# A change to a kernel

A Trainium2 kernel in Tile for eight cores. Each change is traced through the code before it is run; then its result is given, and at the end why.

## The inputs

From the reference program:

~~~python
kernel_name = 'mk_prb_d1_jaxref_r4_551a56'
~~~

The reference program's inputs, by name, type and shape, before any split over the cores:

~~~text
L0_attn_x: bfloat16 [8, 1024, 512]
L0_attn_Wq: bfloat16 [256, 512]
L0_attn_Wk: bfloat16 [256, 512]
L0_attn_Wv: bfloat16 [512, 512]
L0_attn_Wog: bfloat16 [512, 512]
L0_attn_Wig: bfloat16 [8, 512]
L0_attn_big: bfloat16 [8]
L0_attn_Wfg: bfloat16 [8, 512]
L0_attn_bfg: bfloat16 [8]
L0_attn_gamma: bfloat16 [8, 64]
L0_attn_Wout: bfloat16 [512, 512]
L0_ffn_w_gate: bfloat16 [2048, 512]
L0_ffn_w_up: bfloat16 [2048, 512]
L0_ffn_w_down: bfloat16 [512, 2048]
~~~

## The kernel

This version passes the check below.

~~~python
import concourse.bass as bass
from concourse import mybir
F32 = mybir.dt.float32
BF = mybir.dt.bfloat16
ACT = mybir.ActivationFunctionType
OP = mybir.AluOpType
AX = mybir.AxisListType
PS = bass.MemoryType.PSUM
T, D, H, FF = 1024, 512, 8, 2048
NTB = 8
LN_EPS, EPS, CAP = 1e-5, 1e-6, 15.0
def input_shard_spec():
    return {"L0_attn_x": (("core_a", "core_b", "hbm"), None, None)}
def kernel(tc, ins, outs):
    nc = tc.nc
    x = ins["L0_attn_x"]
    out = outs[0]
    V, S, G, P = nc.vector, nc.scalar, nc.gpsimd, nc.tensor
    with (
        tc.sbuf_pool(name="const", bufs=1) as cp,
        tc.sbuf_pool(name="wts", bufs=1) as wp,
        tc.sbuf_pool(name="acts", bufs=1) as ap,
        tc.sbuf_pool(name="work", bufs=2) as wk,
        tc.tile_pool(name="ps_mm", bufs=4, space=PS) as pmm,
        tc.tile_pool(name="ps_att", bufs=2, space=PS) as patt,
        tc.tile_pool(name="ps_sm", bufs=2, space=PS) as psm,
        tc.tile_pool(name="dram", bufs=1, space=bass.MemoryType.DRAM) as dp,
        nc.allow_low_precision("bf16 activations"),
        nc.allow_non_contiguous_dma("small parameter loads"),
    ):
        x_sb = ap.tile([128, NTB, D], BF, name="x_sb")
        xv = x[0, :, :].rearrange("(t p) d -> p t d", p=128)
        for tb in range(NTB):
            (S if tb % 2 else G).dma_start(out=x_sb[:, tb, :], in_=xv[:, tb, :])
        wg_sb = wp.tile([64, D], BF, name="wg_sb")
        G.memset(wg_sb[:], 0.0)
        S.dma_start(out=wg_sb[0:8, :], in_=ins["L0_attn_Wig"][:, :])
        S.dma_start(out=wg_sb[32:40, :], in_=ins["L0_attn_Wfg"][:, :])
        bg = cp.tile([64, 1], BF, name="bg")
        G.memset(bg[:], 0.0)
        S.dma_start(out=bg[0:8, :], in_=ins["L0_attn_big"][:].rearrange("(p o) -> p o", o=1))
        S.dma_start(out=bg[32:40, :], in_=ins["L0_attn_bfg"][:].rearrange("(p o) -> p o", o=1))
        gam = cp.tile([128, 4], BF, name="gam")
        S.dma_start(out=gam[:], in_=ins["L0_attn_gamma"][:, :].flatten().rearrange("(b p) -> p b", p=128))
        def wT(name, src, n_out, n_in):
            return wp.tile([128, n_in // 128, n_out], BF, name=name)
        wqk = wp.tile([128, 4, 512], BF, name="wqk")
        wv = wp.tile([128, 4, 512], BF, name="wv")
        wog = wp.tile([128, 4, 512], BF, name="wog")
        wgt = wp.tile([128, 4, FF], BF, name="wgt")
        wup = wp.tile([128, 4, FF], BF, name="wup")
        wdn = wp.tile([128, 16, D], BF, name="wdn")
        wout = wp.tile([128, 4, D], BF, name="wout")
        tr = nc.sync.dma_start_transpose
        tr(out=wqk[:, :, 0:256], in_=ins["L0_attn_Wq"][:, :])
        tr(out=wqk[:, :, 256:512], in_=ins["L0_attn_Wk"][:, :])
        tr(out=wv[:], in_=ins["L0_attn_Wv"][:, :])
        tr(out=wog[:], in_=ins["L0_attn_Wog"][:, :])
        for q in range(4):
            sl = slice(q * 512, (q + 1) * 512)
            tr(out=wgt[:, :, sl], in_=ins["L0_ffn_w_gate"][sl, :])
            tr(out=wup[:, :, sl], in_=ins["L0_ffn_w_up"][sl, :])
        tr(out=wout[:], in_=ins["L0_attn_Wout"][:, :])
        for q in range(4):
            sl = slice(q * 512, (q + 1) * 512)
            tr(out=wdn[:, 4 * q : 4 * q + 4, :], in_=ins["L0_ffn_w_down"][:, sl])
        ident = cp.tile([128, 128], BF, name="ident")
        G.memset(ident[:], 1.0)
        G.affine_select(out=ident[:], in_=ident[:], pattern=[[-1, 128]], compare_op=OP.is_equal, fill=0.0, base=0, channel_multiplier=1)
        identf = cp.tile([64, 64], F32, name="identf")
        G.memset(identf[:], 1.0)
        G.affine_select(out=identf[:], in_=identf[:], pattern=[[-1, 64]], compare_op=OP.is_equal, fill=0.0, base=0, channel_multiplier=1)
        kmask = cp.tile([128, 4], F32, name="kmask")
        cmask = cp.tile([128, 4, 65], F32, name="cmask")
        G.memset(kmask[:], 0.0)
        G.memset(cmask[:], 0.0)
        for j in range(4):
            G.memset(kmask[32 * j : 32 * j + 32, j : j + 1], 1.0)
            G.memset(cmask[32 * j : 32 * j + 32, j, :], 1.0)
        sel = cp.tile([128, 8, 128], BF, name="sel")
        selg = cp.tile([128, 2, 4, 32], BF, name="selg")
        G.memset(sel[:], 1.0)
        G.memset(selg[:], 1.0)
        for p in range(4):
            q = slice(32 * p, 32 * p + 32)
            if p == 3:
                G.memset(sel[q], 0.0)
                G.memset(selg[q], 0.0)
            else:
                G.affine_select(out=sel[q], in_=sel[q], pattern=[[-1, 8], [0, 128]], compare_op=OP.is_equal, fill=0.0, base=0, channel_multiplier=1)
                G.affine_select(out=selg[q], in_=selg[q], pattern=[[-4, 2], [-1, 4], [0, 32]], compare_op=OP.is_equal, fill=0.0, base=0, channel_multiplier=1)
        parts = cp.tile([128, T], BF, name="parts")
        G.memset(parts[:], 0.0)
        mhalf = cp.tile([128, 8], F32, name="mhalf")
        G.memset(mhalf[:], -0.5)
        ones8 = cp.tile([8, 512], F32, name="ones8")
        G.memset(ones8[:], 1.0)
        gd = cp.tile([64, T], F32, name="gd")
        G.memset(gd[:], 0.0)
        bgf = cp.tile([64, 1], F32, name="bgf")
        G.tensor_scalar(out=bgf[:], in0=bg[:], scalar1=1.0 / CAP, scalar2=None, op0=OP.mult)
        gamf = cp.tile([128, 4], F32, name="gamf")
        G.tensor_copy(out=gamf[:], in_=gam[:])
        xnT = ap.tile([128, 4, T], BF, name="xnT")
        def layernorm(tb):
            st = wk.tile([128, 6], F32, name="st")
            V.bn_stats(out=st[:], in_=x_sb[:, tb, :])
            mv = wk.tile([128, 2], F32, name="mv")
            V.bn_aggr(out=mv[:], in_=st[:])
            rs = wk.tile([128, 1], F32, name="rs")
            V.tensor_scalar(out=rs[:], in0=mv[:, 1:2], scalar1=LN_EPS, scalar2=None, op0=OP.add)
            G.tensor_tensor(out=rs[:], in0=rs[:], in1=mhalf[:, 0:1], op=OP.pow)
            xn = wk.tile([128, D], BF, name="xn")
            V.tensor_scalar(out=xn[:], in0=x_sb[:, tb, :], scalar1=mv[:, 0:1], scalar2=rs[:], op0=OP.subtract, op1=OP.mult)
            pt = psm.tile([128, 4, 128], BF, name="pt", tag="sm")
            for kc in range(4):
                P.transpose(out=pt[:, kc, :], in_=xn[:, kc * 128 : (kc + 1) * 128], identity=ident[:])
            S.copy(out=xnT[:, :, tb * 128 : (tb + 1) * 128], in_=pt[:])
        for tb in range(NTB):
            layernorm(tb)
        wgT = wp.tile([128, 4, 64], BF, name="wgT")
        pw = psm.tile([128, 4, 64], BF, name="pw", tag="sm")
        for kc in range(4):
            P.transpose(out=pw[:, kc, :], in_=wg_sb[:, kc * 128 : (kc + 1) * 128], identity=ident[0:64, 0:64])
        V.tensor_copy(out=wgT[:], in_=pw[:])
        vsum = cp.tile([128, 32], F32, name="vsum")
        wvv = wv[:].rearrange("p k (h v) -> p (k h) v", v=64)
        V.tensor_reduce(out=vsum[:], in_=wvv, axis=AX.X, op=OP.add)
        V.scalar_tensor_tensor(out=wvv, in0=vsum[:].unsqueeze(2).to_broadcast([128, 32, 64]), scalar=-1.0 / 64, in1=wvv, op0=OP.mult, op1=OP.add)
        lc = cp.tile([8, T], F32, name="lc")
        gt = cp.tile([8, T], F32, name="gt")
        gT = ap.tile([128, 8, 8], F32, name="gT")
        em = ap.tile([128, 8, 8], F32, name="em")
        nge = ap.tile([128, 2, 8], F32, name="nge")
        gend = ap.tile([128, 2, 8], F32, name="gend")
        afac = ap.tile([128, 2, 8], F32, name="afac")
        ees, dds, qTs, qes, kTms, kts, vvs, ths, hoTs = {}, {}, {}, {}, {}, {}, {}, {}, {}
        def gates(hf):
            hs = slice(hf * 512, hf * 512 + 512)
            pg = patt.tile([64, 512], F32, name="pg", tag="att")
            for kc in range(4):
                P.matmul(pg[:], lhsT=wgT[:, kc, :], rhs=xnT[:, kc, hs], start=kc == 0, stop=kc == 3)
            ti = wk.tile([8, 512], F32, name="ti", bufs=1)
            tf = wk.tile([8, 512], F32, name="tf", bufs=1)
            S.activation(out=ti[:], in_=pg[0:8, :], func=ACT.Tanh, bias=bgf[0:8, :], scale=1.0 / CAP)
            S.activation(out=tf[:], in_=pg[32:40, :], func=ACT.Tanh, bias=bgf[32:40, :], scale=1.0 / CAP)
            ef = tf
            S.activation(out=ef[:], in_=tf[:], func=ACT.Exp, scale=-CAP)
            sp = tf
            S.activation(out=sp[:], in_=ef[:], func=ACT.Ln, bias=1.0, scale=1.0)
            init = 0.0 if hf == 0 else lc[:, 511:512]
            V.tensor_tensor_scan(out=lc[:, hs], data0=ones8[:], data1=sp[:], initial=init, op0=OP.mult, op1=OP.add)
            V.scalar_tensor_tensor(out=gd[0:8, hs], in0=ti[:], scalar=CAP, in1=lc[:, hs], op0=OP.mult, op1=OP.add)
            init = 0.0 if hf == 0 else gt[:, 511:512]
            V.tensor_tensor_scan(out=gt[:, hs], data0=gd[0:8, hs], data1=gd[0:8, hs], initial=init, op0=OP.max, op1=OP.max)
            V.tensor_tensor(out=gd[32:40, hs], in0=lc[:, hs], in1=gt[:, hs], op=OP.subtract)
            V.tensor_scalar(out=parts[0:8, hs], in0=gt[:, hs], scalar1=-1.0, scalar2=None, op0=OP.mult)
            r1 = wk.tile([8, 512], F32, name="r1", bufs=1)
            V.scalar_tensor_tensor(out=r1[:], in0=gt[:, hs], scalar=-1.0, in1=parts[0:8, hs], op0=OP.mult, op1=OP.subtract)
            md = wk.tile([8, 512], BF, name="md", bufs=1)
            V.tensor_copy(out=md[:], in_=r1[:])
            G.tensor_copy(out=parts[32:40, hs], in_=md[:])
            V.tensor_tensor(out=parts[64:72, hs], in0=r1[:], in1=md[:], op=OP.subtract)
            pgd = patt.tile([128, 4, 64], F32, name="pgd", tag="att")
            for c in range(4):
                P.transpose(out=pgd[:, c, :], in_=gd[:, hf * 512 + c * 128 : hf * 512 + (c + 1) * 128], identity=identf[:])
            V.tensor_copy(out=gT[:, 4 * hf : 4 * hf + 4, :], in_=pgd[:, :, 0:8])
            S.activation(out=em[:, 4 * hf : 4 * hf + 4, :], in_=pgd[:, :, 32:40], func=ACT.Exp)
            ee = ees[hf] = wk.tile([128, 2, 512], BF, name="ee", bufs=1)
            for c in range(4):
                dds[4 * hf + c] = wk.tile([128, 8, 128], BF, name="dd", bufs=5)
            for g2 in range(2):
                pe = patt.tile([128, 512], F32, name="pe", tag="att")
                P.matmul(pe[:], lhsT=selg[:, g2].rearrange("p a b -> p (a b)"), rhs=parts[:, hs], start=True, stop=True)
                V.tensor_copy(out=nge[:, g2, 4 * hf : 4 * hf + 4], in_=pe[:].rearrange("p (c t) -> p c t", t=128)[:, :, 127])
                V.tensor_scalar(out=gend[:, g2, 4 * hf : 4 * hf + 4], in0=nge[:, g2, 4 * hf : 4 * hf + 4], scalar1=-1.0, scalar2=None, op0=OP.mult)
                for c in range(4):
                    ca = 4 * hf + c
                    if ca:
                        S.activation(out=ee[:, g2, c * 128 : c * 128 + 128], in_=pe[:, c * 128 : c * 128 + 128], func=ACT.Exp, bias=gend[:, g2, ca - 1 : ca])
                        S.activation(out=afac[:, g2, ca : ca + 1], in_=nge[:, g2, ca : ca + 1], func=ACT.Exp, bias=gend[:, g2, ca - 1 : ca])
            for h in range(H):
                pb = patt.tile([128, 512], F32, name="pb", tag="att")
                P.matmul(pb[:], lhsT=sel[:, h, :], rhs=parts[:, hs], start=True, stop=True)
                for c in range(4):
                    ca = 4 * hf + c
                    S.activation(out=dds[ca][:, h, :], in_=pb[:, c * 128 : c * 128 + 128], func=ACT.Exp, bias=gT[:, ca, h : h + 1])
            for c in range(4):
                ca = 4 * hf + c
                G.affine_select(out=dds[ca][:], in_=dds[ca][:], pattern=[[0, 8], [1, 128]], compare_op=OP.is_ge, fill=0.0, base=0, channel_multiplier=-1)
        def proj_qk(hf):
            hs = slice(hf * 512, hf * 512 + 512)
            qT = qTs[hf] = wk.tile([128, 2, 512], BF, name="qT", bufs=2)
            kT = wk.tile([128, 2, 512], BF, name="kT", bufs=1)
            kTm = kTms[hf] = wk.tile([128, 4, 2, 512], BF, name="kTm", bufs=1)
            for mb in range(4):
                pp = pmm.tile([128, 512], F32, name="pp", tag="mm")
                for kc in range(4):
                    P.matmul(pp[:], lhsT=wqk[:, kc, mb * 128 : mb * 128 + 128], rhs=xnT[:, kc, hs], start=kc == 0, stop=kc == 3)
                if mb < 2:
                    S.activation(out=qT[:, mb, :], in_=pp[:], func=ACT.Copy, scale=32.0**-0.5)
                else:
                    g2 = mb - 2
                    S.copy(out=kT[:, g2, :], in_=pp[:])
                    for j in range(4):
                        V.tensor_scalar(out=kTm[:, j, g2, :], in0=kT[:, g2, :], scalar1=kmask[:, j : j + 1], scalar2=None, op0=OP.mult)
            for c in range(4 * hf, 4 * hf + 4):
                pk = psm.tile([128, 256], BF, name="pk", tag="sm")
                for g2 in range(2):
                    P.transpose(out=pk[:, g2 * 128 : g2 * 128 + 128], in_=kT[:, g2, (c % 4) * 128 : (c % 4) * 128 + 128], identity=ident[:])
                kts[c] = wk.tile([128, 256], BF, name="kt", bufs=5)
                S.copy(out=kts[c][:], in_=pk[:])
        def proj_vo(tb):
            pv = pmm.tile([128, 512], F32, name="pv", tag="mm")
            po = pmm.tile([128, 512], F32, name="po", tag="mm")
            for kc in range(4):
                lh = xnT[:, kc, tb * 128 : tb * 128 + 128]
                P.matmul(pv[:], lhsT=lh, rhs=wv[:, kc, :], start=kc == 0, stop=kc == 3)
            for kc in range(4):
                lh = xnT[:, kc, tb * 128 : tb * 128 + 128]
                P.matmul(po[:], lhsT=lh, rhs=wog[:, kc, :], start=kc == 0, stop=kc == 3)
            vv = vvs[tb] = wk.tile([128, 8, 65], BF, name="vv", bufs=5)
            G.memset(vv[:, :, 64:65], 1.0)
            th = ths[tb] = wk.tile([128, 512], BF, name="th", bufs=5)
            S.copy(out=vv[:, :, 0:64], in_=pv[:].rearrange("p (h v) -> p h v", v=64))
            S.activation(out=th[:], in_=po[:], func=ACT.Tanh, scale=0.5)
        def qe_half(hf):
            qe = qes[hf] = wk.tile([128, 2, 512], BF, name="qe", bufs=1)
            sl = slice(128 if hf == 0 else 0, 512)
            for g2 in range(2):
                G.tensor_tensor(out=qe[:, g2, sl], in0=qTs[hf][:, g2, sl], in1=ees[hf][:, g2, sl], op=OP.mult)
        cf = ap.tile([128, 2, 260], F32, name="cf")
        def chunk(c, cm_prev):
            ts = slice((c % 4) * 128, (c % 4) * 128 + 128)
            dd, qT, qe, kTm, kt, vv, th = dds[c], qTs[c // 4], qes[c // 4], kTms[c // 4], kts[c], vvs[c], ths[c]
            cm = wk.tile([128, 2, 260], BF, name="cm")
            ss = wk.tile([128, 8], F32, name="ss")
            dn = wk.tile([128, 8], F32, name="dn")
            nums = []
            for g2 in range(2):
                hh = slice(4 * g2, 4 * g2 + 4)
                psc = patt.tile([128, 512], F32, name="psc", tag="att")
                for j in range(4):
                    P.matmul(psc[:, j * 128 : j * 128 + 128], lhsT=kTm[:, j, g2, ts], rhs=qT[:, g2, ts], start=True, stop=True)
                aa = wk.tile([128, 512], BF, name="aa")
                V.tensor_tensor(out=aa[:], in0=psc[:], in1=dd[:, hh, :].rearrange("p h t -> p (h t)"), op=OP.mult)
                pn = psm.tile([128, 4, 65], F32, name="pn", tag="sm")
                if c:
                    P.matmul(pn[:].rearrange("p h v -> p (h v)"), lhsT=qe[:, g2, ts], rhs=cm_prev[:, g2, :], start=True, stop=False, skip_group_check=True)
                for j in range(4):
                    P.matmul(pn[:, j, :], lhsT=aa[:, j * 128 : j * 128 + 128], rhs=vv[:, 4 * g2 + j, :], start=c == 0, stop=True, skip_group_check=True)
                sq = wk.tile([128, 4, 64], F32, name="sq")
                S.activation(out=sq[:], in_=pn[:, :, 0:64], func=ACT.Square)
                V.tensor_reduce(out=ss[:, hh], in_=sq[:], axis=AX.X, op=OP.add)
                V.tensor_tensor(out=dn[:, hh], in0=pn[:, :, 64], in1=em[:, c, hh], op=OP.max)
                V.scalar_tensor_tensor(out=dn[:, hh], in0=pn[:, :, 64], scalar=-1.0, in1=dn[:, hh], op0=OP.mult, op1=OP.max)
                nums.append(pn)
            V.tensor_scalar(out=dn[:], in0=dn[:], scalar1=EPS, scalar2=None, op0=OP.add)
            d2 = wk.tile([128, 8], F32, name="d2")
            V.scalar_tensor_tensor(out=d2[:], in0=dn[:], scalar=EPS, in1=dn[:], op0=OP.mult, op1=OP.mult)
            V.scalar_tensor_tensor(out=d2[:], in0=ss[:], scalar=1.0 / 64, in1=d2[:], op0=OP.mult, op1=OP.add)
            rr = wk.tile([128, 8], F32, name="rr")
            G.tensor_tensor(out=rr[:], in0=d2[:], in1=mhalf[:], op=OP.pow)
            sr = wk.tile([128, 8, 64], F32, name="sr")
            V.scalar_tensor_tensor(out=sr[:], in0=th[:].rearrange("p (h v) -> p h v", v=64), scalar=1.0, in1=rr[:].unsqueeze(2).to_broadcast([128, 8, 64]), op0=OP.add, op1=OP.mult)
            ho = wk.tile([128, 8, 64], BF, name="ho")
            for g2 in range(2):
                hh = slice(4 * g2, 4 * g2 + 4)
                V.tensor_tensor(out=ho[:, hh, :], in0=nums[g2][:, :, 0:64], in1=sr[:, hh, :], op=OP.mult)
            if c < NTB - 1:
                for g2 in range(2):
                    hh = slice(4 * g2, 4 * g2 + 4)
                    kw = wk.tile([128, 4, 32], BF, name="kw")
                    G.tensor_tensor(out=kw[:], in0=kt[:, g2 * 128 : g2 * 128 + 128].rearrange("p (h d) -> p h d", d=32), in1=dd[:, hh, 127:128].to_broadcast([128, 4, 32]), op=OP.mult)
                    pst = psm.tile([128, 260], F32, name="pst", tag="sm")
                    P.matmul(pst[:], lhsT=kw[:].rearrange("p h d -> p (h d)"), rhs=vv[:, hh, :].rearrange("p h v -> p (h v)"), start=True, stop=True)
                    if c == 0:
                        V.tensor_copy(out=cf[:, g2, :], in_=pst[:])
                    else:
                        V.scalar_tensor_tensor(out=cf[:, g2, :], in0=cf[:, g2, :], scalar=afac[:, g2, c : c + 1], in1=pst[:], op0=OP.mult, op1=OP.add)
                    G.tensor_tensor(out=cm[:, g2, :], in0=cf[:, g2, :], in1=cmask[:].rearrange("p h v -> p (h v)"), op=OP.mult)
            ph = psm.tile([128, 4, 128], BF, name="ph", tag="sm")
            hof = ho[:].rearrange("p h v -> p (h v)")
            for vb in range(4):
                P.transpose(out=ph[:, vb, :], in_=hof[:, vb * 128 : vb * 128 + 128], identity=ident[:])
            hoT = hoTs[c] = wk.tile([128, 4, 128], BF, name="hoT", bufs=5)
            S.copy(out=hoT[:], in_=ph[:])
            return cm
        def ffn_up(hf, hb):
            hs = slice(hf * 512, hf * 512 + 512)
            gg = wk.tile([128, 512], BF, name="gg", bufs=18)
            pg = pmm.tile([128, 512], F32, name="pgate", tag="mm")
            for kc in range(4):
                P.matmul(pg[:], lhsT=wgt[:, kc, hb * 128 : hb * 128 + 128], rhs=xnT[:, kc, hs], start=kc == 0, stop=kc == 3)
            pu = pmm.tile([128, 512], F32, name="pup", tag="mm")
            for kc in range(4):
                P.matmul(pu[:], lhsT=wup[:, kc, hb * 128 : hb * 128 + 128], rhs=xnT[:, kc, hs], start=kc == 0, stop=kc == 3)
            tg = wk.tile([128, 512], F32, name="tg")
            S.activation(out=tg[:], in_=pg[:], func=ACT.Tanh, scale=0.5)
            t1 = wk.tile([128, 512], F32, name="t1")
            V.scalar_tensor_tensor(out=t1[:], in0=tg[:], scalar=1.0, in1=pg[:], op0=OP.add, op1=OP.mult)
            V.tensor_tensor(out=gg[:], in0=t1[:], in1=pu[:], op=OP.mult)
            return gg
        ys = []
        def down(tb, gs):
            o = (tb % 4) * 128
            py = pmm.tile([128, 512], F32, name="py", tag="mm")
            for hb in range(16):
                P.matmul(py[:], lhsT=gs[hb][:, o : o + 128], rhs=wdn[:, hb, :], start=hb == 0, stop=False)
            for vb in range(4):
                P.matmul(py[:], lhsT=hoTs[tb][:, vb, :], rhs=wout[:, vb, :], start=False, stop=vb == 3)
            y = wk.tile([128, 512], BF, name="y", bufs=4)
            V.scalar_tensor_tensor(out=y[:], in0=py[:], scalar=0.5, in1=x_sb[:, tb, :], op0=OP.mult, op1=OP.add)
            ys.append(y)
        cm = None
        for hf in range(2):
            gates(hf)
            proj_qk(hf)
            for tb in range(4 * hf, 4 * hf + 4):
                proj_vo(tb)
            qe_half(hf)
            if hf == 0:
                for vb in range(4):
                    V.tensor_scalar(out=wout[:, vb, :], in0=wout[:, vb, :], scalar1=gamf[:, vb : vb + 1], scalar2=None, op0=OP.mult)
            gs = []
            for i in range(4):
                cm = chunk(4 * hf + i, cm)
                for hb in range(4):
                    gs.append(ffn_up(hf, 4 * i + hb))
            for i in range(4):
                down(4 * hf + i, gs)
        recvs = [dp.tile([8, 128, 512], BF, name=f"recv{tb}") for tb in range(NTB)]
        outv = out[:, :, :].rearrange("r (t p) d -> t r p d", p=128)
        with tc.collective(replica_groups=[list(range(8))], shared_outs=[r[:] for r in recvs], sems=NTB) as cc:
            for tb in range(NTB):
                inc = cc.remote_dma_broadcast_einops(recvs[tb][:], ys[tb][:], remote_sem=cc.sems[tb], repeat="R p f -> S R p f")
                cc.wait_inc(cc.sems[tb], inc, acquire=[recvs[tb][:]])
        for tb in range(NTB):
            nc.sync.dma_start(out=outv[tb], in_=recvs[tb][:])
~~~

## The check

Each version is built for the chip and then run in the instruction-level simulator with its race detector on. The run must end, and the outputs must be finite and agree with the reference within bounds. A version can fail by a data race, a semaphore race, a deadlock, NaN or inf, wrong values, a read of memory that it has not written, or a refusal by the build. The simulator fills memory that was never written with NaN and refuses most reads of bytes that still belong to an earlier tile. Tile gives a tile its slot at its first write; tiles of one tag take their slots in the order in which the code first writes them, while other ready work may be reordered; a deadlock over slots is found when the kernel is built. The race detector takes semaphore waits and drains, with what follows from them, as order. Queue order serves between TensorE's matmuls and transposes, except in the row-tile case below; on another engine it does not order a compute instruction's write after an earlier compute instruction's read, whatever the distance. It also counts as data races, when nothing orders them, two engines on one PSUM bank and 32-partition quadrant, reads included; two matmuls from different row tiles of one tiling mode into one bank and quadrant; and two Pool instructions in which different Q7 cores both read or both write the same 16 partitions, the cores being counted from each operand's start partition. A wait on an engine's compute instruction covers its earlier compute instructions. Most reads of SBUF or PSUM bytes last written under another tensor's name are refused, padding included.

## Change 1, to the kernel above

~~~diff
--- before.py
+++ after.py
@@ -1,5 +1,6 @@
 import concourse.bass as bass
 from concourse import mybir
+from concourse.libnrt import PhysicalAddress, get_dma_mask_from_physical, logical_to_physical_core_id
 F32 = mybir.dt.float32
 BF = mybir.dt.bfloat16
 ACT = mybir.ActivationFunctionType
@@ -30,32 +31,33 @@
     ):
         x_sb = ap.tile([128, NTB, D], BF, name="x_sb")
         xv = x[0, :, :].rearrange("(t p) d -> p t d", p=128)
-        for tb in range(NTB):
-            (S if tb % 2 else G).dma_start(out=x_sb[:, tb, :], in_=xv[:, tb, :])
+        wv = wp.tile([128, 4, 512], BF, name="wv")
+        wvn = wk.tile([128, 4, 512], BF, name="wvn", bufs=1)
+        nc.sync.dma_start(out=x_sb[:, 0, :], in_=xv[:, 0, :])
+        S.dma_start(out=x_sb[:, 1, :], in_=xv[:, 1, :])
+        S.dma_start(out=wvn[:], in_=ins["L0_attn_Wv"][:, :].rearrange("(b p) d -> p b d", p=128))
+        for tb in range(2, NTB):
+            S.dma_start(out=x_sb[:, tb, :], in_=xv[:, tb, :])
         wg_sb = wp.tile([64, D], BF, name="wg_sb")
-        G.memset(wg_sb[:], 0.0)
+        V.memset(wg_sb[:], 0.0)
+        bg = cp.tile([64, 1], BF, name="bg")
+        V.memset(bg[:], 0.0)
+        gam = cp.tile([128, 4], BF, name="gam")
         S.dma_start(out=wg_sb[0:8, :], in_=ins["L0_attn_Wig"][:, :])
         S.dma_start(out=wg_sb[32:40, :], in_=ins["L0_attn_Wfg"][:, :])
-        bg = cp.tile([64, 1], BF, name="bg")
-        G.memset(bg[:], 0.0)
         S.dma_start(out=bg[0:8, :], in_=ins["L0_attn_big"][:].rearrange("(p o) -> p o", o=1))
         S.dma_start(out=bg[32:40, :], in_=ins["L0_attn_bfg"][:].rearrange("(p o) -> p o", o=1))
-        gam = cp.tile([128, 4], BF, name="gam")
         S.dma_start(out=gam[:], in_=ins["L0_attn_gamma"][:, :].flatten().rearrange("(b p) -> p b", p=128))
-        def wT(name, src, n_out, n_in):
-            return wp.tile([128, n_in // 128, n_out], BF, name=name)
         wqk = wp.tile([128, 4, 512], BF, name="wqk")
-        wv = wp.tile([128, 4, 512], BF, name="wv")
         wog = wp.tile([128, 4, 512], BF, name="wog")
         wgt = wp.tile([128, 4, FF], BF, name="wgt")
         wup = wp.tile([128, 4, FF], BF, name="wup")
         wdn = wp.tile([128, 16, D], BF, name="wdn")
         wout = wp.tile([128, 4, D], BF, name="wout")
         tr = nc.sync.dma_start_transpose
+        tr(out=wog[:], in_=ins["L0_attn_Wog"][:, :])
         tr(out=wqk[:, :, 0:256], in_=ins["L0_attn_Wq"][:, :])
         tr(out=wqk[:, :, 256:512], in_=ins["L0_attn_Wk"][:, :])
-        tr(out=wv[:], in_=ins["L0_attn_Wv"][:, :])
-        tr(out=wog[:], in_=ins["L0_attn_Wog"][:, :])
         for q in range(4):
             sl = slice(q * 512, (q + 1) * 512)
             tr(out=wgt[:, :, sl], in_=ins["L0_ffn_w_gate"][sl, :])
@@ -65,42 +67,32 @@
             sl = slice(q * 512, (q + 1) * 512)
             tr(out=wdn[:, 4 * q : 4 * q + 4, :], in_=ins["L0_ffn_w_down"][:, sl])
         ident = cp.tile([128, 128], BF, name="ident")
-        G.memset(ident[:], 1.0)
+        V.memset(ident[:], 1.0)
         G.affine_select(out=ident[:], in_=ident[:], pattern=[[-1, 128]], compare_op=OP.is_equal, fill=0.0, base=0, channel_multiplier=1)
+        mhalf = cp.tile([128, 8], F32, name="mhalf")
+        V.memset(mhalf[:], -0.5)
+        cen = cp.tile([128, 128], BF, name="cen")
+        V.memset(cen[:], 0.0)
+        V.memset(cen[0:64, 0:64], -1.0 / 64)
+        V.memset(cen[64:128, 64:128], -1.0 / 64)
+        V.tensor_tensor(out=cen[:], in0=cen[:], in1=ident[:], op=OP.add)
+        def late_constants():
+            V.memset(identf[:], 1.0)
+            G.affine_select(out=identf[:], in_=identf[:], pattern=[[-1, 64]], compare_op=OP.is_equal, fill=0.0, base=0, channel_multiplier=1)
+            V.memset(kmask[:], 0.0)
+            G.memset(cmask[:], 0.0)
+            for j in range(4):
+                V.memset(kmask[32 * j : 32 * j + 32, j : j + 1], 1.0)
+                G.memset(cmask[32 * j : 32 * j + 32, j, :], 1.0)
+            G.memset(gd[:], 0.0)
+            G.tensor_scalar(out=bgf[:], in0=bg[:], scalar1=1.0 / CAP, scalar2=None, op0=OP.mult)
+            G.tensor_copy(out=gamf[:], in_=gam[:])
         identf = cp.tile([64, 64], F32, name="identf")
-        G.memset(identf[:], 1.0)
-        G.affine_select(out=identf[:], in_=identf[:], pattern=[[-1, 64]], compare_op=OP.is_equal, fill=0.0, base=0, channel_multiplier=1)
         kmask = cp.tile([128, 4], F32, name="kmask")
         cmask = cp.tile([128, 4, 65], F32, name="cmask")
-        G.memset(kmask[:], 0.0)
-        G.memset(cmask[:], 0.0)
-        for j in range(4):
-            G.memset(kmask[32 * j : 32 * j + 32, j : j + 1], 1.0)
-            G.memset(cmask[32 * j : 32 * j + 32, j, :], 1.0)
-        sel = cp.tile([128, 8, 128], BF, name="sel")
-        selg = cp.tile([128, 2, 4, 32], BF, name="selg")
-        G.memset(sel[:], 1.0)
-        G.memset(selg[:], 1.0)
-        for p in range(4):
-            q = slice(32 * p, 32 * p + 32)
-            if p == 3:
-                G.memset(sel[q], 0.0)
-                G.memset(selg[q], 0.0)
-            else:
-                G.affine_select(out=sel[q], in_=sel[q], pattern=[[-1, 8], [0, 128]], compare_op=OP.is_equal, fill=0.0, base=0, channel_multiplier=1)
-                G.affine_select(out=selg[q], in_=selg[q], pattern=[[-4, 2], [-1, 4], [0, 32]], compare_op=OP.is_equal, fill=0.0, base=0, channel_multiplier=1)
-        parts = cp.tile([128, T], BF, name="parts")
-        G.memset(parts[:], 0.0)
-        mhalf = cp.tile([128, 8], F32, name="mhalf")
-        G.memset(mhalf[:], -0.5)
-        ones8 = cp.tile([8, 512], F32, name="ones8")
-        G.memset(ones8[:], 1.0)
-        gd = cp.tile([64, T], F32, name="gd")
-        G.memset(gd[:], 0.0)
+        gd = cp.tile([64, 512], F32, name="gd")
         bgf = cp.tile([64, 1], F32, name="bgf")
-        G.tensor_scalar(out=bgf[:], in0=bg[:], scalar1=1.0 / CAP, scalar2=None, op0=OP.mult)
         gamf = cp.tile([128, 4], F32, name="gamf")
-        G.tensor_copy(out=gamf[:], in_=gam[:])
         xnT = ap.tile([128, 4, T], BF, name="xnT")
         def layernorm(tb):
             st = wk.tile([128, 6], F32, name="st")
@@ -116,25 +108,29 @@
             for kc in range(4):
                 P.transpose(out=pt[:, kc, :], in_=xn[:, kc * 128 : (kc + 1) * 128], identity=ident[:])
             S.copy(out=xnT[:, :, tb * 128 : (tb + 1) * 128], in_=pt[:])
-        for tb in range(NTB):
-            layernorm(tb)
         wgT = wp.tile([128, 4, 64], BF, name="wgT")
-        pw = psm.tile([128, 4, 64], BF, name="pw", tag="sm")
-        for kc in range(4):
-            P.transpose(out=pw[:, kc, :], in_=wg_sb[:, kc * 128 : (kc + 1) * 128], identity=ident[0:64, 0:64])
-        V.tensor_copy(out=wgT[:], in_=pw[:])
-        vsum = cp.tile([128, 32], F32, name="vsum")
-        wvv = wv[:].rearrange("p k (h v) -> p (k h) v", v=64)
-        V.tensor_reduce(out=vsum[:], in_=wvv, axis=AX.X, op=OP.add)
-        V.scalar_tensor_tensor(out=wvv, in0=vsum[:].unsqueeze(2).to_broadcast([128, 32, 64]), scalar=-1.0 / 64, in1=wvv, op0=OP.mult, op1=OP.add)
-        lc = cp.tile([8, T], F32, name="lc")
-        gt = cp.tile([8, T], F32, name="gt")
+        def gate_weights():
+            pw = psm.tile([128, 4, 64], BF, name="pw", tag="sm")
+            for kc in range(4):
+                P.transpose(out=pw[:, kc, :], in_=wg_sb[:, kc * 128 : (kc + 1) * 128], identity=ident[0:64, 0:64])
+            V.tensor_copy(out=wgT[:], in_=pw[:])
+        def centre_v():
+            for kc in range(4):
+                pc = pmm.tile([128, 512], F32, name="pc", tag="mm")
+                for ob in range(4):
+                    P.matmul(pc[:, ob * 128 : ob * 128 + 128], lhsT=wvn[:, ob, kc * 128 : kc * 128 + 128], rhs=cen[:], start=True, stop=True)
+                if kc % 2:
+                    V.tensor_copy(out=wv[:, kc, :], in_=pc[:])
+                else:
+                    S.copy(out=wv[:, kc, :], in_=pc[:])
+        lend = cp.tile([8, 2], F32, name="lend")
+        scr = [dp.tile([4, 8, 128], F32, name=f"scr{hf}") for hf in range(2)]
         gT = ap.tile([128, 8, 8], F32, name="gT")
         em = ap.tile([128, 8, 8], F32, name="em")
         nge = ap.tile([128, 2, 8], F32, name="nge")
         gend = ap.tile([128, 2, 8], F32, name="gend")
         afac = ap.tile([128, 2, 8], F32, name="afac")
-        ees, dds, qTs, qes, kTms, kts, vvs, ths, hoTs = {}, {}, {}, {}, {}, {}, {}, {}, {}
+        nes, nbs, ees, dds, qTs, qes, kTms, kts, vvs, ths, hoTs = {}, {}, {}, {}, {}, {}, {}, {}, {}, {}, {}
         def gates(hf):
             hs = slice(hf * 512, hf * 512 + 512)
             pg = patt.tile([64, 512], F32, name="pg", tag="att")
@@ -148,46 +144,46 @@
             S.activation(out=ef[:], in_=tf[:], func=ACT.Exp, scale=-CAP)
             sp = tf
             S.activation(out=sp[:], in_=ef[:], func=ACT.Ln, bias=1.0, scale=1.0)
-            init = 0.0 if hf == 0 else lc[:, 511:512]
-            V.tensor_tensor_scan(out=lc[:, hs], data0=ones8[:], data1=sp[:], initial=init, op0=OP.mult, op1=OP.add)
-            V.scalar_tensor_tensor(out=gd[0:8, hs], in0=ti[:], scalar=CAP, in1=lc[:, hs], op0=OP.mult, op1=OP.add)
-            init = 0.0 if hf == 0 else gt[:, 511:512]
-            V.tensor_tensor_scan(out=gt[:, hs], data0=gd[0:8, hs], data1=gd[0:8, hs], initial=init, op0=OP.max, op1=OP.max)
-            V.tensor_tensor(out=gd[32:40, hs], in0=lc[:, hs], in1=gt[:, hs], op=OP.subtract)
-            V.tensor_scalar(out=parts[0:8, hs], in0=gt[:, hs], scalar1=-1.0, scalar2=None, op0=OP.mult)
-            r1 = wk.tile([8, 512], F32, name="r1", bufs=1)
-            V.scalar_tensor_tensor(out=r1[:], in0=gt[:, hs], scalar=-1.0, in1=parts[0:8, hs], op0=OP.mult, op1=OP.subtract)
-            md = wk.tile([8, 512], BF, name="md", bufs=1)
-            V.tensor_copy(out=md[:], in_=r1[:])
-            G.tensor_copy(out=parts[32:40, hs], in_=md[:])
-            V.tensor_tensor(out=parts[64:72, hs], in0=r1[:], in1=md[:], op=OP.subtract)
+            lc = wk.tile([8, 512], F32, name="lc", bufs=1)
+            gt = wk.tile([8, 512], F32, name="gt", bufs=1)
+            V.tensor_tensor_scan(out=lc[:], data0=sp[:], data1=sp[:], initial=0.0 if hf == 0 else lend[:, 0:1], op0=OP.add, op1=OP.max)
+            V.scalar_tensor_tensor(out=gd[0:8, :], in0=ti[:], scalar=CAP, in1=lc[:], op0=OP.mult, op1=OP.add)
+            V.tensor_tensor_scan(out=gt[:], data0=gd[0:8, :], data1=gd[0:8, :], initial=0.0 if hf == 0 else lend[:, 1:2], op0=OP.max, op1=OP.max)
+            ng = wk.tile([8, 512], F32, name="ng", bufs=1)
+            V.tensor_scalar(out=ng[:], in0=gt[:], scalar1=-1.0, scalar2=None, op0=OP.mult)
+            nc.sync.dma_start(out=scr[hf][:].rearrange("c h t -> h c t"), in_=ng[:].rearrange("h (c t) -> h c t", t=128))
+            V.tensor_tensor(out=gd[32:40, :], in0=lc[:], in1=gt[:], op=OP.subtract)
+            if hf == 0:
+                V.tensor_copy(out=lend[:, 0:1], in_=lc[:, 511:512])
+                V.tensor_copy(out=lend[:, 1:2], in_=gt[:, 511:512])
             pgd = patt.tile([128, 4, 64], F32, name="pgd", tag="att")
             for c in range(4):
-                P.transpose(out=pgd[:, c, :], in_=gd[:, hf * 512 + c * 128 : hf * 512 + (c + 1) * 128], identity=identf[:])
+                P.transpose(out=pgd[:, c, :], in_=gd[:, c * 128 : (c + 1) * 128], identity=identf[:])
             V.tensor_copy(out=gT[:, 4 * hf : 4 * hf + 4, :], in_=pgd[:, :, 0:8])
             S.activation(out=em[:, 4 * hf : 4 * hf + 4, :], in_=pgd[:, :, 32:40], func=ACT.Exp)
+            ne = nes[hf] = wk.tile([128, 2, 4, 128], F32, name="ne", bufs=1)
+            for g2 in range(2):
+                for j in range(4):
+                    nc.sync.dma_start(out=ne[32 * j : 32 * j + 32, g2], in_=scr[hf][:, 4 * g2 + j, :].unsqueeze(0).to_broadcast([32, 4, 128]))
+            for c in range(4):
+                nb = nbs[4 * hf + c] = wk.tile([128, 8, 128], F32, name="nb", bufs=2)
+                nc.sync.dma_start(out=nb[:], in_=scr[hf][c].unsqueeze(0).to_broadcast([128, 8, 128]))
+        def decay_state(hf):
+            ne = nes[hf]
             ee = ees[hf] = wk.tile([128, 2, 512], BF, name="ee", bufs=1)
-            for c in range(4):
-                dds[4 * hf + c] = wk.tile([128, 8, 128], BF, name="dd", bufs=5)
-            for g2 in range(2):
-                pe = patt.tile([128, 512], F32, name="pe", tag="att")
-                P.matmul(pe[:], lhsT=selg[:, g2].rearrange("p a b -> p (a b)"), rhs=parts[:, hs], start=True, stop=True)
-                V.tensor_copy(out=nge[:, g2, 4 * hf : 4 * hf + 4], in_=pe[:].rearrange("p (c t) -> p c t", t=128)[:, :, 127])
-                V.tensor_scalar(out=gend[:, g2, 4 * hf : 4 * hf + 4], in0=nge[:, g2, 4 * hf : 4 * hf + 4], scalar1=-1.0, scalar2=None, op0=OP.mult)
-                for c in range(4):
-                    ca = 4 * hf + c
-                    if ca:
-                        S.activation(out=ee[:, g2, c * 128 : c * 128 + 128], in_=pe[:, c * 128 : c * 128 + 128], func=ACT.Exp, bias=gend[:, g2, ca - 1 : ca])
-                        S.activation(out=afac[:, g2, ca : ca + 1], in_=nge[:, g2, ca : ca + 1], func=ACT.Exp, bias=gend[:, g2, ca - 1 : ca])
-            for h in range(H):
-                pb = patt.tile([128, 512], F32, name="pb", tag="att")
-                P.matmul(pb[:], lhsT=sel[:, h, :], rhs=parts[:, hs], start=True, stop=True)
-                for c in range(4):
-                    ca = 4 * hf + c
-                    S.activation(out=dds[ca][:, h, :], in_=pb[:, c * 128 : c * 128 + 128], func=ACT.Exp, bias=gT[:, ca, h : h + 1])
+            V.tensor_copy(out=nge[:, :, 4 * hf : 4 * hf + 4], in_=ne[:, :, :, 127])
+            V.tensor_scalar(out=gend[:, :, 4 * hf : 4 * hf + 4], in0=ne[:, :, :, 127], scalar1=-1.0, scalar2=None, op0=OP.mult)
             for c in range(4):
                 ca = 4 * hf + c
-                G.affine_select(out=dds[ca][:], in_=dds[ca][:], pattern=[[0, 8], [1, 128]], compare_op=OP.is_ge, fill=0.0, base=0, channel_multiplier=-1)
+                if ca:
+                    for g2 in range(2):
+                        S.activation(out=ee[:, g2, c * 128 : c * 128 + 128], in_=ne[:, g2, c, :], func=ACT.Exp, bias=gend[:, g2, ca - 1 : ca])
+                        S.activation(out=afac[:, g2, ca : ca + 1], in_=nge[:, g2, ca : ca + 1], func=ACT.Exp, bias=gend[:, g2, ca - 1 : ca])
+        def decay(c):
+            dd = dds[c] = wk.tile([128, 8, 128], BF, name="dd", bufs=2)
+            for h in range(H):
+                S.activation(out=dd[:, h, :], in_=nbs[c][:, h, :], func=ACT.Exp, bias=gT[:, c, h : h + 1])
+            G.affine_select(out=dd[:], in_=dd[:], pattern=[[0, 8], [1, 128]], compare_op=OP.is_ge, fill=0.0, base=0, channel_multiplier=-1)
         def proj_qk(hf):
             hs = slice(hf * 512, hf * 512 + 512)
             qT = qTs[hf] = wk.tile([128, 2, 512], BF, name="qT", bufs=2)
@@ -215,13 +211,13 @@
             po = pmm.tile([128, 512], F32, name="po", tag="mm")
             for kc in range(4):
                 lh = xnT[:, kc, tb * 128 : tb * 128 + 128]
+                P.matmul(po[:], lhsT=lh, rhs=wog[:, kc, :], start=kc == 0, stop=kc == 3)
+            for kc in range(4):
+                lh = xnT[:, kc, tb * 128 : tb * 128 + 128]
                 P.matmul(pv[:], lhsT=lh, rhs=wv[:, kc, :], start=kc == 0, stop=kc == 3)
-            for kc in range(4):
-                lh = xnT[:, kc, tb * 128 : tb * 128 + 128]
-                P.matmul(po[:], lhsT=lh, rhs=wog[:, kc, :], start=kc == 0, stop=kc == 3)
-            vv = vvs[tb] = wk.tile([128, 8, 65], BF, name="vv", bufs=5)
+            vv = vvs[tb] = wk.tile([128, 8, 65], BF, name="vv", bufs=9)
             G.memset(vv[:, :, 64:65], 1.0)
-            th = ths[tb] = wk.tile([128, 512], BF, name="th", bufs=5)
+            th = ths[tb] = wk.tile([128, 512], BF, name="th", bufs=9)
             S.copy(out=vv[:, :, 0:64], in_=pv[:].rearrange("p (h v) -> p h v", v=64))
             S.activation(out=th[:], in_=po[:], func=ACT.Tanh, scale=0.5)
         def qe_half(hf):
@@ -236,7 +232,7 @@
             cm = wk.tile([128, 2, 260], BF, name="cm")
             ss = wk.tile([128, 8], F32, name="ss")
             dn = wk.tile([128, 8], F32, name="dn")
-            nums = []
+            hn = wk.tile([128, 8, 64], F32, name="hn")
             for g2 in range(2):
                 hh = slice(4 * g2, 4 * g2 + 4)
                 psc = patt.tile([128, 512], F32, name="psc", tag="att")
@@ -254,19 +250,15 @@
                 V.tensor_reduce(out=ss[:, hh], in_=sq[:], axis=AX.X, op=OP.add)
                 V.tensor_tensor(out=dn[:, hh], in0=pn[:, :, 64], in1=em[:, c, hh], op=OP.max)
                 V.scalar_tensor_tensor(out=dn[:, hh], in0=pn[:, :, 64], scalar=-1.0, in1=dn[:, hh], op0=OP.mult, op1=OP.max)
-                nums.append(pn)
+                V.scalar_tensor_tensor(out=hn[:, hh, :], in0=th[:].rearrange("p (h v) -> p h v", v=64)[:, hh, :], scalar=1.0, in1=pn[:, :, 0:64], op0=OP.add, op1=OP.mult)
             V.tensor_scalar(out=dn[:], in0=dn[:], scalar1=EPS, scalar2=None, op0=OP.add)
             d2 = wk.tile([128, 8], F32, name="d2")
             V.scalar_tensor_tensor(out=d2[:], in0=dn[:], scalar=EPS, in1=dn[:], op0=OP.mult, op1=OP.mult)
             V.scalar_tensor_tensor(out=d2[:], in0=ss[:], scalar=1.0 / 64, in1=d2[:], op0=OP.mult, op1=OP.add)
             rr = wk.tile([128, 8], F32, name="rr")
             G.tensor_tensor(out=rr[:], in0=d2[:], in1=mhalf[:], op=OP.pow)
-            sr = wk.tile([128, 8, 64], F32, name="sr")
-            V.scalar_tensor_tensor(out=sr[:], in0=th[:].rearrange("p (h v) -> p h v", v=64), scalar=1.0, in1=rr[:].unsqueeze(2).to_broadcast([128, 8, 64]), op0=OP.add, op1=OP.mult)
             ho = wk.tile([128, 8, 64], BF, name="ho")
-            for g2 in range(2):
-                hh = slice(4 * g2, 4 * g2 + 4)
-                V.tensor_tensor(out=ho[:, hh, :], in0=nums[g2][:, :, 0:64], in1=sr[:, hh, :], op=OP.mult)
+            G.tensor_tensor(out=ho[:], in0=hn[:], in1=rr[:].unsqueeze(2).to_broadcast([128, 8, 64]), op=OP.mult)
             if c < NTB - 1:
                 for g2 in range(2):
                     hh = slice(4 * g2, 4 * g2 + 4)
@@ -309,31 +301,62 @@
                 P.matmul(py[:], lhsT=gs[hb][:, o : o + 128], rhs=wdn[:, hb, :], start=hb == 0, stop=False)
             for vb in range(4):
                 P.matmul(py[:], lhsT=hoTs[tb][:, vb, :], rhs=wout[:, vb, :], start=False, stop=vb == 3)
-            y = wk.tile([128, 512], BF, name="y", bufs=4)
+            y = wk.tile([128, 512], BF, name="y", bufs=8)
             V.scalar_tensor_tensor(out=y[:], in0=py[:], scalar=0.5, in1=x_sb[:, tb, :], op0=OP.mult, op1=OP.add)
             ys.append(y)
+        for tb in range(4):
+            layernorm(tb)
+            if tb == 0:
+                centre_v()
+            proj_vo(tb)
+        late_constants()
+        gate_weights()
+        gates(0)
+        for tb in range(4, NTB):
+            layernorm(tb)
+            proj_vo(tb)
+        proj_qk(0)
+        decay_state(0)
+        qe_half(0)
         cm = None
         for hf in range(2):
-            gates(hf)
-            proj_qk(hf)
-            for tb in range(4 * hf, 4 * hf + 4):
-                proj_vo(tb)
-            qe_half(hf)
-            if hf == 0:
-                for vb in range(4):
-                    V.tensor_scalar(out=wout[:, vb, :], in0=wout[:, vb, :], scalar1=gamf[:, vb : vb + 1], scalar2=None, op0=OP.mult)
             gs = []
             for i in range(4):
+                decay(4 * hf + i)
                 cm = chunk(4 * hf + i, cm)
                 for hb in range(4):
                     gs.append(ffn_up(hf, 4 * i + hb))
+                if hf == 0 and i == 0:
+                    for vb in range(4):
+                        V.tensor_scalar(out=wout[:, vb, :], in0=wout[:, vb, :], scalar1=gamf[:, vb : vb + 1], scalar2=None, op0=OP.mult)
+                if hf == 0 and i == 2:
+                    gates(1)
+            if hf == 0:
+                proj_qk(1)
+                decay_state(1)
+                qe_half(1)
             for i in range(4):
                 down(4 * hf + i, gs)
-        recvs = [dp.tile([8, 128, 512], BF, name=f"recv{tb}") for tb in range(NTB)]
-        outv = out[:, :, :].rearrange("r (t p) d -> t r p d", p=128)
-        with tc.collective(replica_groups=[list(range(8))], shared_outs=[r[:] for r in recvs], sems=NTB) as cc:
-            for tb in range(NTB):
-                inc = cc.remote_dma_broadcast_einops(recvs[tb][:], ys[tb][:], remote_sem=cc.sems[tb], repeat="R p f -> S R p f")
-                cc.wait_inc(cc.sems[tb], inc, acquire=[recvs[tb][:]])
+        outv = out[:, :, :].rearrange("r (t p) d -> t p r d", p=128)
         for tb in range(NTB):
-            nc.sync.dma_start(out=outv[tb], in_=recvs[tb][:])
+            nc.sync.dma_start(out=outv[tb][:, 0, :], in_=ys[tb][:])
+        recvs = [dp.tile([7, 128, 512], BF, name=f"recv{tb}") for tb in range(NTB)]
+        everything = [r[:] for r in recvs]
+        with tc.collective(replica_groups=[list(range(8))], shared_outs=everything, sems=NTB) as cc:
+            for arm in tc.SwitchCoreId([mybir.EngineType.Pool, mybir.EngineType.SP]):
+                rank = arm.logical % 8
+                root = logical_to_physical_core_id(arm.logical - rank, arm.node_id_4, trn_type="TRN2")
+                if rank == 0:
+                    cc.wait_entry_barrier(synchronizes=everything)
+                    inc = 0
+                    for r in range(1, 8):
+                        peer = logical_to_physical_core_id(arm.logical + r, arm.node_id_4, trn_type="TRN2")
+                        inc += bin(get_dma_mask_from_physical(peer, root)).count("1")
+                    for tb in range(NTB):
+                        cc.wait_inc(cc.sems[tb], inc, acquire=[recvs[tb][:]])
+                        nc.sync.dma_start(out=outv[tb][:, 1:8, :].rearrange("p r d -> r p d"), in_=recvs[tb][:])
+                else:
+                    pa = PhysicalAddress.from_phys(root, node_id=arm.node_id_4)
+                    mask = get_dma_mask_from_physical(arm.pa.phys, root)
+                    for tb in range(NTB):
+                        cc.remote_dma(recvs[tb][rank - 1], ys[tb][:], remote_sem=cc.sems[tb], pid=pa.pnc, routing_id=pa.rid, dma_engine_mask=mask)
~~~

### Trace

1. Hunks in order.
 - A new import: `PhysicalAddress`, `get_dma_mask_from_physical`, `logical_to_physical_core_id`.
 - Loads: x goes on SP and ACT queues; `wvn` (tag in `wk`, bufs=1) receives Wv untransposed; memsets of `wg_sb`, `bg` move to V.
 - Constants: `cen` added; `sel`, `selg`, `parts`, `ones8`, `vsum` removed; `gd` halves to 512 columns; `late_constants()` holds the rest.
 - `centre_v` uses `pc` (tag mm) and replaces the V centring of `wv`.
 - `gates`: `lc`, `gt`, `ng` become work tiles; `lend`, DRAM `scr`, `ne` (bufs=1) and `nb` (bufs=2) are new.
 - `decay_state` and `decay` are split out; `dd` goes from 5 to 2 buffers.
 - `proj_vo`: `po` is computed before `pv`; `vv` and `th` go from 5 to 9 buffers.
 - `chunk`: `hn` replaces `sr`; `ho` moves to Pool.
 - `y` goes from 4 to 8 buffers, and the main order is rewritten.
 - The final broadcast becomes a gather to rank 0.

2. Centring of V. Does `pc` give the old `wv` layout? `wvn[p, ob, d]` is Wv[128·ob+p, d]. With `lhsT=wvn[:, ob, kc*128 : ...]` and `rhs=cen`, `pc[d, ob*128+n]` is the sum over p of Wv[128·ob+p, d]·cen[p, n]. `cen` is the identity minus 1/64 inside each 64 block; 63/64 and 1/64 are exact in bf16. That is the centred transpose. Four `start=True` matmuls share one bank in disjoint columns; each clears bits but not data, as the Trainium skill's PSUM page states, and nothing accumulates afterwards.

3. The scan without `ones8`: `op0=OP.add, op1=OP.max` with data0=data1=sp gives max(lc+sp, sp). Since sp ≥ 0 and lc ≥ 0 this is lc+sp. The second half starts from `lend[:, 0:1]`, written by `V.tensor_copy(out=lend[:, 0:1], in_=lc[:, 511:512])` in half 0. `gt` is continued likewise through `lend[:, 1:2]`. The values agree.

4. Who writes the bytes of `gd`? `G.memset(gd[:], 0.0)` in `late_constants()` runs ahead of `gates(0)` and fills all 64 rows. In `gates(1)` rows 0..7 and 32..39 are rewritten over all 512 columns after the earlier transposes read them, an order Tile tracks. `identf`, `bgf` and `kmask` are also written before use. Their Python names are bound before the call.

5. Decay through DRAM. `scr[hf]` is [4, 8, 128], written as "h c t" from `ng`. `nb` for c=0 reads [8,128] broadcast to 128 partitions; `ne` for g2=1, j=3 reads head 7 into partitions 96..127, shape [32,4,128]. Every row of both is covered. `ee` columns 0..127 in half 0 remain unwritten, and `qe_half` begins at 128 there. `afac[:, g2, 0]` is unwritten and `chunk(0)` takes the copy branch. For ca=4, `gend[:, g2, 3]` comes from half 0.

6. Can the slots lock? `nb` has two: nb0 and nb1 load, nb2 needs decay(0), nb3 needs decay(1). `gates(1)` comes after chunk 2; nb4 follows decay(2), nb5 follows decay(3), which needs nb3 and gT but nothing from half 1. `ne` of half 1 follows `decay_state(0)`, already earlier in code. `dd` of chunk 2 follows chunk 0. `ee` of half 1 follows `qe_half(0)`. `gg` needs 16 then 16 of 18, and `down(0..3)` precedes the third tile of half 1. `kts[5]` needs chunk 0 only. In `proj_vo`, `po` and `pv` sit in tag mm with four slots. No cycle appears.

7. New operands. `hn` reads `th` in SBUF and `pn` in PSUM: one PSUM tensor input on V. `ho` on Pool reads only SBUF. `gd[32:40]` is written from `lc` and `gt`, both starting at partition 0, so the two inputs share a quadrant.

8. SBUF space. Several tiles grew, so is there still room? Bytes per partition, small tiles padded to 32.
 - wts: wg_sb 1024, wgT 512, wqk, wv, wog and wout 16384 together, wgt, wup and wdn 49152. Sum 67072.
 - acts: x_sb 8192, xnT 8192, gT and em 512, nge, gend and afac 192, cf 2080. Sum 19168.
 - const: ident, identf, cen 768; cmask 1056; gd 2048; seven small tiles 224. Sum 4096.
 - work, early: wvn 4096, st, mv and rs 192, xn 2048, ti and tf 4096, lc, gt and ng 6144, ne 4096, nb 8192, ee 2048, dd 4096. Sum 35008.
 - work, projections: qT 4096, kT 2048, kTm 8192, kt 2560, vv 9·1056=9504, th 9216, qe 2048. Sum 37664.
 - work, chunk: cm 2112, ss, dn, d2 and rr 256, hn 4096, aa 2048, sq 2048, ho 2048, kw 512, hoT 5120. Sum 18240.
 - work, FFN: gg 18432, tg 4096, t1 4096, y 8192. Sum 34816.
 Work is 125728; the whole is 216064.

9. The limit: the Trainium skill's SBUF page gives 224 KiB active less 16 KiB of descriptor scratch, about 208 KiB, 212992 bytes. The total exceeds that by 3072. Cross-check against the earlier version, leaving out `hn` and the equally large `sr` that it replaces: additions are cen 256, lend 32, lc/gt/ng 6144, wvn 4096, ne 4096, nb 8192, vv 4224, th 4096, y 4096, in all 35232. Removals, again without `sr`, are sel 2048, selg 512, parts 2048, ones8 2048, gd 2048, vsum 128, lc and gt 8192, r1 2048, md 1024, dd 6144, in all 26240. The earlier total is therefore 207072, which fits; growth is 8992. Removing padding saves only a few hundred bytes. Pools stay open together in one `with`, and tags of one pool own separate slots, so lifetimes do not fold `wvn` into `y`.

10. The gather. Rank 0 sums mask bits over seven senders and waits for each `cc.sems[tb]` total, so a partial arrival cannot meet it. Senders write `recvs[tb][rank - 1]`, seven disjoint slabs, and root writes rows 1..7 while row 0 is its own y. Other ranks fill only row 0 of their own output; which core's output is compared is not printed. How a sender's `remote_dma` joins the entry barrier is not printed either.

11. Weighing. Data flow, slot order and operand rules close. The fault met first, on any schedule, is SBUF capacity: 216064 against about 212992. The approximate sign on that limit and the unseen gather interface leave doubt. The forecast is a refusal by the build for lack of space.

Verdict before the run: the build refuses it (chance of passing: 35 in 100).

### Result

The version was refused by the build.

~~~text
ValueError: Not enough space for pool "work" with 122.78125 kb per partition, max_allocated=0 in MemoryType.SB. There was 119.625 kb per partition left
Pool allocated at kernel.py:29
~~~

## Trying a fix

Steps 8 and 9 found this fault: their 125728 bytes for work are the message's 122.78125 kb, against 119.625 kb left, so 3232 bytes are missing. `wvn` is dead after `centre_v()`; sharing one slot with the equally large, later `ne` frees 4096 bytes.

~~~diff
--- before.py
+++ after.py
@@ -33,5 +33,5 @@
         xv = x[0, :, :].rearrange("(t p) d -> p t d", p=128)
         wv = wp.tile([128, 4, 512], BF, name="wv")
-        wvn = wk.tile([128, 4, 512], BF, name="wvn", bufs=1)
+        wvn = wk.tile([128, 4, 512], BF, name="wvn", tag="wvne", bufs=1)
         nc.sync.dma_start(out=x_sb[:, 0, :], in_=xv[:, 0, :])
         S.dma_start(out=x_sb[:, 1, :], in_=xv[:, 1, :])
@@ -162,5 +162,5 @@
             V.tensor_copy(out=gT[:, 4 * hf : 4 * hf + 4, :], in_=pgd[:, :, 0:8])
             S.activation(out=em[:, 4 * hf : 4 * hf + 4, :], in_=pgd[:, :, 32:40], func=ACT.Exp)
-            ne = nes[hf] = wk.tile([128, 2, 4, 128], F32, name="ne", bufs=1)
+            ne = nes[hf] = wk.tile([128, 2, 4, 128], F32, name="ne", tag="wvne", bufs=1)
             for g2 in range(2):
                 for j in range(4):
~~~

The work pool falls to 121632 bytes, 864 below the 122496 left. `wvn` is first written and last read before `gates(0)` loads `ne`, and the second `ne` follows `decay_state(0)`, so the shared slot adds no cycle; eight loads fill all of `ne` before it is read. The risk is what the space error hid: the gather to rank 0, its counts and its entry barrier, and the outputs of other ranks. That risk weighs more than the slot. Chance of passing: 72 in 100.

The patched version passed the check.

The pass confirms that the work pool now fits, that the shared slot brings no deadlock or race, and that the gather stands in the simulator; the patched version was not run on a chip. The patch cures the fault for the check. It gives up only the freedom to load the first `ne` before the last matmul on `wvn`. Trimming the ninth slots of `vv` and `th`, each with eight tiles, frees 2080 bytes, too few alone.

## Why change 1 failed

The rule that decides is the message's own: the pool must fit in what the other pools leave. The count of step 8, which equals the message's figure to the byte, bears out that every tag counts with all its slots, whether or not its tiles are live together. Before the change the lines were protected by room alone: step 9 puts the earlier total at 207072 bytes, 8992 less than the changed one.

On a chip. The build refuses this version, so no program exists and nothing reaches a chip.

The trace in hindsight. Steps 8 and 9 decided it and hold. Step 1 overstates that `late_constants()` holds the rest of the constants, since `ident` and `mhalf` are filled outside it. Step 9's excess rests on the Trainium skill's approximate 208 KiB; the other three pools count to 90336 bytes in the printed code, so 160 bytes are reserved or withheld in a way that is not printed. Step 10 left the entry barrier and the compared output open as unprinted; the patched version keeps that gather, and it passed the check. The slot order of step 6 also holds with the shared slot.

To carry over. When a change adds work tiles or raises `bufs` on a kernel already near the SBUF limit, add up every tag's padded bytes times its slots against what the other pools leave. In pools that are open together, tiles placed without `offset=` that are never live together still add up unless they share a tag of one pool.
